# A change to a kernel

A Trainium2 kernel in raw Bass. Each change is traced through the code before it is run; then its result is given, and at the end why.

## The inputs

The reference program's inputs, by name, type and shape:

~~~text
x: float32 [8, 512, 256]
cond_256: float32 [8, 64]
L0_cond_Wd: float32 [128, 256]
L0_cond_bd: float32 [128]
L0_cond_Wu: float32 [256, 128]
L0_cond_bu: float32 [256]
L0_cond_Wdd: float32 [32768, 64]
L0_cond_bdd: float32 [32768]
L0_cond_Wdu: float32 [32768, 64]
L0_cond_bdu: float32 [32768]
L1_cond_norm_w: float32 [256, 64]
L1_cond_up_w: float32 [2048, 256]
L1_cond_down_w: float32 [256, 1024]
L2_cond_weight: float32 [256]
L2_cond_bias: float32 [256]
L2_cond_lin_w: float32 [256, 64]
L2_cond_lin_b: float32 [256]
L3_cond_attn_gamma_w: float32 [256, 64]
L3_cond_attn_beta_w: float32 [256, 64]
L3_cond_W_q: float32 [256, 256]
L3_cond_W_k: float32 [256, 256]
L3_cond_W_v: float32 [256, 256]
L3_cond_W_o: float32 [256, 256]
L3_cond_attn_alpha_w: float32 [256, 64]
L3_cond_ffn_gamma_w: float32 [256, 64]
L3_cond_ffn_beta_w: float32 [256, 64]
L3_cond_gate_w: float32 [1024, 256]
L3_cond_hidden_w: float32 [1024, 256]
L3_cond_out_w: float32 [256, 1024]
L3_cond_out_b: float32 [256]
L3_cond_ffn_alpha_w: float32 [256, 64]
~~~

## The kernel

This version passes the check below. Parts that the changes do not touch are left out, as marked.

~~~python
import numpy as np
import concourse.bass as bass
from concourse import mybir
from contextlib import ExitStack
F32 = mybir.dt.float32
F32R = mybir.dt.float32r
BF16 = mybir.dt.bfloat16
ALU = mybir.AluOpType
ACT = mybir.ActivationFunctionType
AX = mybir.AxisListType
P = 128
NB = 8
L = 512
D = 256
DC = D // P
TT = L // P
# ... lines 17 to 20 left out
NH = 16
DH = D // NH
DMA = 16
ROUND = 12582912.0
V_SCALE, V_AGAMMA, V_ABETA, V_FGAMMA, V_FBETA, NV = range(6)
# ... lines 26 to 38 left out
def column(cvec, v, c, b):
    o = (v * DC + c) * NB + b
# ... lines 41 to 51 left out
def build(nc, x, x_t, cond_block, cond_t, cond_w, wdd_t, wdu_t, base_w, bd, rows, down_t,
          pieces, eye, out, stop_after=9):
    with ExitStack() as whole:
# ... lines 55 to 63 left out
        k.bank = [whole.enter_context(nc.psum_tensor(f"bank{i}", [P, 512], F32))
                  for i in range(8)]
        k.passed = k.sem("passed")
        k.xres = sb("xres", [P, NB, TT * D], F32)
        k.ident = sb("ident", [P, P], F32)
        k.cvec = sb("cvec", [P, NV * DC * NB], F32)
        k.cond = sb("cond", [H, NB], F32)
# ... lines 71 to 73 left out
        with ExitStack() as mlp:
# ... lines 75 to 78 left out
            k.wdb = sb("wdb", [P, NB, DC * BN], F32, mlp)
            k.wub = sb("wub", [P, NB, D], F32, mlp)
# ... lines 81 to 84 left out
            k.b2 = sb("b2", [P, NB, D], F32, mlp)
# ... lines 86 to 102 left out
def prepare(k, stack):
# ... lines 104 to 119 left out
    scratch = nc.dram_tensor("delta_scratch", (2, 2, NB, NC, 4, 512), F32, kind="Internal").ap()
# ... lines 121 to 137 left out
    with nc.Block() as block:
# ... lines 139 to 174 left out
        def _(act):
            act.wait_ge(down_in, DMA)
            act.activation(junk, down, ACT.Abs, accum_out=small[:, 0:1]).then_inc(abs_ready, 1)
            for b in range(NB):
# ... lines 179 to 181 left out
            for c in range(2 * NC):
# ... lines 183 to 187 left out
                act.activation(delta[:, c % NC, :], bank[c % 4][:, :], ACT.Copy)\
                   .then_inc(delta_evac, 1)
                if c % (NC // 2) == NC // 2 - 1:
# ... lines 191 to 193 left out
                    for j in range(4):
                        for half in range(2):
                            r = 32 * j + NB * half
                            act.dma_start(scratch[m, half, :, slots, j, :],
                                          delta[r:r + NB, slots, :])\
# ... lines 199 to 205 left out
                if c in up_at:
                    n = up_at[c]
                    act.wait_ge(up_in[n], DMA)
                    act.activation(part(k.up_hi, n), whole[:, n % 2, :], ACT.Copy)\
# ... lines 210 to 215 left out
        def _(dve):
# ... lines 217 to 227 left out
            link(dve.tensor_scalar(down, down, ROUND, 1.0, ALU.subtract, ALU.min))
# ... lines 229 to 231 left out
            link(dve.tensor_copy(k.cvec[:, :],
                                 bank[4][:, 0:NV * DC * NB]))
            sc = k.cvec[:, V_SCALE * DC * NB:(V_SCALE + 1) * DC * NB]
            link(dve.tensor_scalar_add(sc, sc, 1.0))
            dve.wait_ge(consts_in, 7 * DMA)
            for b in range(NB):
# ... lines 238 to 240 left out
            w_b = row[:, R_WEIGHT, :].unsqueeze(1).to_broadcast([P, NB, D])
            b_b = row[:, R_BIAS, :].unsqueeze(1).to_broadcast([P, NB, D])
            link(dve.tensor_tensor(k.w2[:, :], row[:, R_WEIGHT, :], row[:, R_WEIGHT, :],
                                   ALU.mult))
            dve.wait_ge(tanh_ready, NB)
# ... lines 246 to 252 left out
            for n in range(UPS):
                dve.wait_ge(hi_ready, n + 1)
                if n == UPS - 1:
                    dve.wait_ge(raw_in[0], 2 * DMA)
                    link(dve.scalar_tensor_tensor(
                        k.wdb[:, :, :], k.wdb[:, :, :], 0.1,
                        base[:, 0, :].unsqueeze(1).to_broadcast([P, NB, D]), ALU.mult, ALU.add))
                dve.tensor_tensor(part(k.up_lo, n), whole[:, n % 2, :], part(k.up_hi, n),
                                  ALU.subtract).then_inc(lo_ready, 1)
        @block.tensor
        def _(pe):
# ... lines 264 to 268 left out
            for v in range(NV):
                for c in range(DC):
                    o = (v * DC + c) * NB
                    last = pe.matmul(bank[4][:, o:o + NB], cw[:, v, c * P:(c + 1) * P],
                                     k.cond[:, :], start=True, stop=True)
            last.then_inc(cvec_mm, 1)
            for b in range(NB):
# ... lines 276 to 292 left out
def adapter_and_mlp(k, stack):
# ... lines 294 to 298 left out
    full = sb("full", [P, DC, 2 * P], F32, stack)
    relu = full[:, :, :].rearrange("p c t -> p (c t)")
# ... lines 301 to 337 left out
    LAST = NB - 1
    HP = PC // 2
    assert NB == 2 * NG
# ... lines 341 to 344 left out
    with k.nc.Block() as block:
        @block.sync
        def _(sp):
# ... lines 348 to 366 left out
            with sp.Fori(1, LAST) as b:
# ... lines 368 to 371 left out
            load_weights(LAST)
        @block.tensor
        def _(pe):
# ... lines 375 to 433 left out
            def body(b, first, last, ahead=True):
                for t in range(TT):
                    up(b, t, 0)
                    if t == 1 and not last:
                        adapter_up(b + 1)
                    if not (first and t < 2):
                        down(*((b - 1, t + 2) if t < 2 else (b, t - 2)))
                    if t == 0 and not last:
                        adapter_down(b + 1)
                    up(b, t, 1)
                    if not (first and t == 0):
                        quant_transposes(*((b - 1, 3) if t == 0 else (b, t - 1)))
                    if not last:
                        if t >= 2:
                            norm_transposes(b + 1, t - 2)
# ... lines 449 to 454 left out
            with pe.Fori(1, LAST - 1) as b:
                body(b, False, False)
            body(LAST - 1, False, False, False)
            body(LAST, False, True, False)
            down(LAST, 2)
            quant_transposes(LAST, 3)
            down(LAST, 3)
        @block.scalar
        def _(act):
# ... lines 464 to 475 left out
            def scaled(b, half):
# ... lines 477 to 482 left out
                for c in range(DC):
                    act.activation(full[:, c, :], f[:, c * 2 * P:(c + 1) * 2 * P], ACT.Copy,
                                   scale=column(k.cvec, V_SCALE, c, b))\
# ... lines 486 to 492 left out
            def split_weights(b):
                act.wait_ge(w_in, (b + 1) * DMA)
                act.activation(half_piece(k.wt_hi, b), xt_flat, ACT.Copy).then_inc(wt_hi_ready, 1)
            def copy_quant(b, t):
                act.wait_ge(qt_mm, b * 4 + t + 1)
                wait(act, y_mm, b * 4 + t)
                act.activation(quant_t[:, :, :], qt_view, ACT.Copy).then_inc(qt_ready, 1)
            def body(b, first, last, ahead=True):
                scaled(b, 1)
                if first:
                    split_weights(0)
                for t in range(TT):
                    gelu_of(b, t, 0)
                    if t == 0 and not last:
                        relu_of(b + 1)
                    gelu_of(b, t, 1)
                    if not (first and t == 0):
                        copy_quant(*((b - 1, 3) if t == 0 else (b, t - 1)))
                    if not last:
                        if t == 1:
                            mean_squares(b + 1)
                            split_weights(b + 1)
                        if t == 2:
                            scaled(b + 1, 0)
# ... lines 517 to 520 left out
            with act.Fori(1, LAST - 1) as b:
                body(b, False, False)
            body(LAST - 1, False, False, False)
            body(LAST, False, True, False)
            copy_quant(LAST, 3)
        @block.vector
        def _(dve):
# ... lines 528 to 556 left out
            def split_h(b, half):
                dve.wait_ge(full_ready, b * 4 + 2 * half + 2)
                wait(dve, value_mm, b * 8 + 4 * half - 4)
                dve.tensor_copy(h_hi[:, :, half * 2 * P:(half + 1) * 2 * P], full[:, :, :])\
# ... lines 561 to 568 left out
            def quantise(b, t):
# ... lines 570 to 587 left out
                dve.tensor_scalar(quant[:, :], act_out[:, :], ROUND, 127.0,
                                  ALU.subtract, ALU.min).then_inc(quant_ready, 1)
# ... lines 590 to 603 left out
            def centre(b):
                dve.wait_ge(rstd_ready, b + 1)
                for t in range(TT):
                    part = pick(k.xres, b, slice(t * D, (t + 1) * D))
                    dve.tensor_scalar(part, part, mv[:, t, 0:1], rstd[:, t:t + 1], ALU.subtract,
                                      ALU.mult).then_inc(xc_ready, 1)
            def body(b, first, last, ahead=True):
                split_h(b, 1)
                if first:
                    split_inputs(1)
                for t in range(TT):
                    product(b, t, 0)
                    if t == 2 and not first:
                        centre(b - 1)
                    if not (first and t < 2):
                        add_mlp(*((b - 1, t + 2) if t < 2 else (b, t - 2)))
                    if t == 0 and not last:
                        split_relu(b + 1)
                    if t == 1 and not last:
                        add_adapter(b + 1)
                    product(b, t, 1)
                    quantise(b, t)
                    if not last:
                        if t == 1:
                            normalise(b + 1)
                        if t == 2:
                            split_h(b + 1, 0)
                            if ahead:
                                split_inputs(b + 2)
# ... lines 633 to 639 left out
            with dve.Fori(1, LAST - 1) as b:
                body(b, False, False)
            body(LAST - 1, False, False, False)
            body(LAST, False, True, False)
            add_mlp(LAST, 2)
            add_mlp(LAST, 3)
            centre(LAST)
        @block.gpsimd
        def _(pool):
            def lo(out, value, hi, sem):
                alone(pool, k.passed)
                pool.tensor_tensor(out, value, hi, ALU.subtract)\
# ... lines 652 to 682 left out
            def split_h(b, half):
                pool.wait_ge(hh_ready, b * 2 + half + 1)
                lo(h_lo[:, :, half * 2 * P:(half + 1) * 2 * P], full[:, :, :],
# ... lines 686 to 711 left out
            def body(b, first, last, ahead=True):
                split_h(b, 1)
                if first:
                    rest_weights(0)
                    split_inputs(1)
                if not last:
                    add_bias(b + 1)
                    split_relu(b + 1)
                if not first:
                    norm_scale(b - 1)
                if not last:
                    rms_of(b + 1)
                    rest_weights(b + 1)
                if not last:
                    split_h(b + 1, 0)
                if ahead:
                    split_inputs(b + 2)
                if not first:
                    condition(b - 1)
# ... lines 731 to 736 left out
            with pool.Fori(1, LAST - 1) as b:
                body(b, False, False)
            body(LAST - 1, False, False, False)
            body(LAST, False, True, False)
            norm_scale(LAST)
            condition(LAST)
def transformer(k, stack):
    nc, bank, sb = k.nc, k.bank, k.sb
    STEPS, QUADS = NH * TT, NH // 4
# ... lines 746 to 754 left out
    heads = sb("heads", [P, TT, D], F32, stack)
    split = sb("split", [P, 2, 2 * L], F32, stack)
    xn_a = split[:, 0].rearrange("p (t d) -> p t d", t=TT)
    full_a = split[:, 1].rearrange("p (c t) -> p c t", c=DC)
    act_t = [sb(f"exit_{n}", [P, DC, L], F32R, stack) for n in ("hi", "lo")]
# ... lines 760 to 777 left out
    scratch = nc.dram_tensor("qk_scratch", (NB, 2, 2, 2, P, L), F32, kind="Internal").ap()
    S, ST = bank[0:2], bank[2:4]
    PV, T, M = bank[4], bank[5], bank[6:8]
# ... lines 781 to 785 left out
    a_xt, a_full, a_hi, a_lo = s("a_xt"), s("a_full"), s("a_hi"), s("a_lo")
# ... lines 787 to 796 left out
    cond_ready, alpha_mm, alpha_ready = s("cond_ready"), s("alpha_mm"), s("alpha_ready")
    ab_ready, o_mm, o_hi, o_lo = s("ab_ready"), s("o_mm"), s("o_hi"), s("o_lo")
    wo_mm, wo_scaled, x4_ready = s("wo_mm"), s("wo_scaled"), s("x4_ready")
    c_ms, c_mse, c_rms, c_xn = s("c_ms"), s("c_mse"), s("c_rms"), s("c_xn")
    c_xt, c_full, c_hi, c_lo = s("c_xt"), s("c_full"), s("c_hi"), s("c_lo")
    x4b_ready = s("x4b_ready")
    gate_mm, hid_mm, tanh_ready, silu_ready = s("gate_mm"), s("hid_mm"), s("t_tanh"), s("silu")
    hid_ready, hid_hi, hid_lo = s("hid_ready"), s("hid_hi"), s("hid_lo")
    out_mm, out_scaled, x5_ready, stored = s("out_mm"), s("out_sc"), s("x5_ready"), s("stored")
    LAST = NB - 1
# ... lines 807 to 816 stand in the diff
    def ahead(b, step):
        n = step + LEAD
        return (b + n // STEPS, n % STEPS // 16, n % 16)
    with nc.Block() as block:
        @block.sync
        def _(sp):
            def store_qk(b, n):
                sp.wait_ge(qk_hi, b * 4 + n + 1)
                sp.wait_ge(qk_lo, b * 4 + n + 1)
                dst = scratch[b:b + 1] if isinstance(b, int) else scratch[bass.ds(b, 1)]
                sp.dma_start(dst[:, n // 2, n % 2].rearrange("o h q t -> q (o h) t"),
                             split[:, n % 2].rearrange("q (h t) -> q h t", h=2))\
                  .then_inc(qk_out[n % 2], DMA)
            def load_stacks(b, g):
# ... lines 831 to 833 left out
                wait(sp, st_mm, (b - 1) * STEPS + 16 * g + 16)
                src = scratch[b:b + 1] if isinstance(b, int) else scratch[bass.ds(b, 1)]
                for which, dst, parts in ((0, stack_q, (0, 0, 1)), (1, stack_k, (0, 1, 0))):
                    for a in range(2):
                        for i, hl in enumerate(parts):
                            r = 64 * a + DH * i
                            rows = src[:, which, a, hl, 32 * g:32 * g + 32, :]
# ... lines 841 to 851 left out
            def store_out(b, half):
                sp.wait_ge(x5_ready, b * 2 + half + 1)
# ... lines 854 to 858 left out
            def body(b, entry, attend, leave, leave_before):
                if attend:
                    load_stacks(b, 3)
                if leave_before:
                    store_out(b - 2, 1)
                if attend:
                    store_max(b, 1)
                if entry:
                    for n in range(4):
                        store_qk(b + 1, n)
                    load_stacks(b + 1, 0)
                if attend:
                    store_max(b, 2)
                if entry:
                    load_stacks(b + 1, 1)
                if attend:
                    store_max(b, 3)
                if entry:
                    load_stacks(b + 1, 2)
                if leave:
                    store_out(b - 1, 0)
                if entry:
                    store_max(b + 1, 0)
# ... lines 882 to 892 left out
            with sp.Fori(2, LAST) as b:
                body(b, True, True, True, True)
            body(LAST, False, True, True, True)
            body(NB, False, False, True, True)
            store_out(LAST, 1)
            sp.wait_ge(stored, 2 * NB * DMA)
        @block.tensor
        def _(pe):
            last_use = {}
            def claim(which, taken_by, value):
                wait(pe, *last_use[which])
                last_use[which] = (taken_by, value)
            def transposes(out, src, c, done):
                for t in range(TT):
                    last = pe.transpose(out[:, t * P:(t + 1) * P], src[:, t, c * P:(c + 1) * P],
                                        k.ident[:, :])
# ... lines 909 to 916 stand in the diff
                claim(n % 2, qk_lo, b * 4 + n + 1)
                for c in range(DC):
                    o = n // 2 * 512 + c * 256 + n % 2 * P
                    last = matmul3(pe, M[n % 2][:, :], pair(W, o, P), [x[:, c, :] for x in h_t],
                                   c == 0, c == DC - 1)
                last.then_inc(qk_mm, 1)
            def token_major(out, left, t, o, done):
                for i in range(2):
                    for c in range(DC):
# ... lines 926 to 929 left out
            def project_v(b, i):
                claim(i, vn_ready, b * 2 + i + 1)
                token_major(M[i], h_t, 2 * i, 1024, v_mm)
            def scores(b, g, i):
                j, t = divmod(i, 4)
                n = b * STEPS + 16 * g + i
# ... lines 936 to 942 left out
            def max_transpose(b, g):
                pe.wait_ge(max_ready, b * STEPS + 16 * g + 16)
                claim("T", minus_ready, b * 4 + g + 1)
                pe.transpose(T[0:16, 0:P], maxes[:, g % 2, :], k.ident[:, :])\
                  .then_inc(max_mm, 1)
            def scores_t(b, g, i):
                t, j = divmod(i, 4)
                n = b * STEPS + 16 * g + i
# ... lines 951 to 957 left out
            def weigh_values(b, g, t):
                pe.wait_ge(exp_ready, b * STEPS + 16 * g + 4 * t + 4)
# ... lines 960 to 967 left out
            def head_transposes(b, g):
                pe.wait_ge(ht_ready, b * 4 + g + 1)
                claim("T", heads_ready, b * 4 + g + 1)
                for t in range(TT):
                    last = pe.transpose(T[:, t * P:(t + 1) * P], heads_t[:, t * P:(t + 1) * P],
                                        k.ident[:, :])
                last.then_inc(heads_mm, 1)
            def alpha_rows(b):
                pe.wait_ge(cond_ready, b + 1)
                claim("T", alpha_ready, b + 1)
                pe.matmul(T[:, :], cond_b[:, 0:1].to_broadcast([H, P]), alpha_w[:, :],
# ... lines 979 to 986 stand in the diff
                claim(i, wo_scaled, b * 2 + i + 1)
                token_major(M[i], act_t, 2 * i, 1536, wo_mm)
            def exit_transposes(b, c):
                pe.wait_ge(c_xn, b * 4 + 4)
                claim("T", c_full, b * 2 + c + 1)
                transposes(T, xn_c, c, c_xt)
            def mlp_in(b, half, i, which):
                n = b * 8 + half * 4 + i
                if i == 0 and half == 0:
                    pe.wait_ge(c_hi, b + 1)
                    pe.wait_ge(c_lo, b + 1)
                claim(which, (silu_ready, hid_ready)[which], n + 1)
                for e in range(2):
                    for c in range(DC):
                        o = c * FF + (2 * i + e) * P
                        last = matmul3(pe, M[which][:, e * 2 * P:(e + 1) * 2 * P],
                                       [w[:, G_GATE + which, o:o + P] for w in W],
                                       [x[:, c, half * 2 * P:(half + 1) * 2 * P] for x in act_t],
                                       c == 0, c == DC - 1)
                last.then_inc((gate_mm, hid_mm)[which], 1)
            def mlp_out(b, half, quarter):
                i, part = divmod(quarter, 2)
                if quarter == 0:
                    claim(1, out_scaled, b * 2 + half + 1)
                done = b * 8 + half * 4 + 2 * part + 2
                pe.wait_ge(hid_hi, done)
                pe.wait_ge(hid_lo, done)
                for m in range(4 * part, 4 * part + 4):
                    x = [y[:, m, i * P:(i + 1) * P] for y in hid]
                    last = matmul3(pe, M[1][:, i * D:(i + 1) * D], x,
                                   [w[:, G_OUT, m * D:(m + 1) * D] for w in W],
# ... lines 1018 to 1029 stand in the diff
                    g, i = divmod(step, 16)
                    if attend:
                        scores_t(b, g, i)
                        if entry or step + LEAD < STEPS:
                            scores(*ahead(b, step))
                    if i == 2 and (leave if g == 0 else attend):
                        weigh_values(*((b - 1, 3, 3) if g == 0 else (b, g - 1, 3)))
                    if attend and i in (6, 10, 14):
# ... lines 1038 to 1048 stand in the diff
                            exit_transposes(b - 1, EXIT_T.index(step))
                        name, half, n = unit(step)
                        if name in ("gate", "hidden"):
                            mlp_in(b - 1, half, n, int(name == "hidden"))
                        if name == "out":
                            mlp_out(b - 1, half, n)
                    if entry:
                        if step in ENTRY_T:
                            entry_transposes(b + 1, ENTRY_T.index(step))
                        if step in QK:
# ... lines 1059 to 1065 stand in the diff
            entry_transposes(0, 0)
            entry_transposes(0, 1)
            for n in range(4):
                project_qk(0, n)
            project_v(0, 0)
            project_v(0, 1)
            for n in range(LEAD):
# ... lines 1073 to 1084 stand in the diff
                ms, done, out = ((rms_a, a_ms, junk[:, :]), (rms_c, c_ms, xn_c[:, 0, :]))[which]
                if which == 1:
                    wait(act, hid_ready, b * 8)
                for t in range(TT):
                    if which == 1:
                        act.wait_ge(x4_ready, b * 2 + t // 2 + 1)
                    wait(act, done, b * 4 + t)
                    wait(act, (a_mse, c_mse)[which], b)
                    act.activation(out, pick(k.xres, b, slice(t * D, (t + 1) * D)),
                                   ACT.Square, accum_out=ms[:, 0, t:t + 1]).then_inc(done, 1)
            def modulate(b, c, which):
                if which == 0:
                    act.wait_ge(a_xt, b * 2 + c + 1)
                    wait(act, qk_out[1], b * 2 * DMA)
                    full, done, v = full_a, a_full, V_AGAMMA
                else:
                    act.wait_ge(c_xt, b * 2 + c + 1)
# ... lines 1102 to 1108 stand in the diff
                act.wait_ge(qk_mm, b * 4 + n + 1)
                wait(act, qk_out[n % 2], (b * 2 + n // 2) * DMA)
                act.activation(split[:, n % 2, 0:L].bitcast(F32R), M[n % 2][:, :], ACT.Copy)\
                   .then_inc(qk_hi, 1)
            def copy_v(b, i):
                act.wait_ge(v_mm, b * 2 + i + 1)
                wait(act, v_ready, b)
                act.activation(
                    v_next[:, 2 * i:2 * i + 2, 0:NH * VW]
                    .rearrange("p t (h c) -> p t h c", c=VW)[:, :, :, 0:DH],
                    M[i][:, :].rearrange("p (t h c) -> p t h c", t=2, c=DH), ACT.Copy)\
                   .then_inc(vn_ready, 1)
            def exp(b, g, i):
                t, j = divmod(i, 4)
                act.wait_ge(st_mm, b * STEPS + 16 * g + i + 1)
                if j == 0:
                    wait(act, pv_mm, b * 16 + g * 4 + t - 1)
                act.activation(probs[:, t % 2, j, :], ST[i % 2][:, :], ACT.Exp, scale=DH ** -0.5)\
                   .then_inc(exp_ready, 1)
            def copy_heads(b, g):
                act.wait_ge(pv_mm, b * 16 + g * 4 + 4)
                wait(act, heads_mm, b * 4 + g)
                act.activation(heads_t[:, :], PV[:, :], ACT.Copy).then_inc(ht_ready, 1)
            def copy_alpha(b):
                act.wait_ge(alpha_mm, b + 1)
                wait(act, out_scaled, b * 2)
                act.activation(alpha[:, :, :].rearrange("p a d -> p (a d)"), T[:, :], ACT.Copy)\
                   .then_inc(alpha_ready, 1)
# ... lines 1137 to 1143 stand in the diff
                wait(act, hid_ready, n)
                act.activation(gate, M[0][:, :], ACT.Tanh, scale=0.5).then_inc(tanh_ready, 1)
            def split_hidden(b, half, i):
                n = b * 8 + half * 4 + i
                act.wait_ge(hid_ready, n + 1)
                wait(act, out_mm, b * 2 + half)
                act.activation(hid[0][:, 2 * i:2 * i + 2, :].rearrange("p c t -> p (c t)"),
                               hidden[:, i % 2, :], ACT.Copy).then_inc(hid_hi, 1)
            def body(b, entry, attend, leave):
                for step in range(STEPS):
                    g, i = divmod(step, 16)
                    if attend:
                        exp(b, g, i)
# ... lines 1157 to 1166 stand in the diff
                            modulate(b - 1, EXIT_T.index(step), 1)
                        name, half, n = unit(step - 2)
                        if name == "hidden":
                            split_hidden(b - 1, half, n)
                        name, half, n = unit(step)
                        if name == "gate":
                            tanh(b - 1, half, n)
                    if entry:
                        if step == 0:
                            mean_squares(b + 1, 0)
                        if step in ENTRY_T:
                            modulate(b + 1, ENTRY_T.index(step), 0)
                        if step - 1 in QK:
                            split_qk(b + 1, QK.index(step - 1))
                        if step - 1 in V:
                            copy_v(b + 1, V.index(step - 1))
# ... lines 1183 to 1192 left out
            with act.Fori(2, LAST) as b:
                body(b, True, True, True)
            body(LAST, False, True, True)
            body(NB, False, False, True)
        @block.vector
        def _(dve):
            def normalise(b, which):
                if which == 0:
                    dve.wait_ge(a_rms, b + 1)
                    wait(dve, qk_out[0], b * 2 * DMA)
                    rms, xn, done = rms_a, xn_a, a_xn
                else:
                    dve.wait_ge(c_rms, b + 1)
                    wait(dve, hid_ready, b * 8)
                    wait(dve, x5_ready, b * 2)
# ... lines 1208 to 1211 left out
            def round_full(b, which):
                if which == 0:
                    dve.wait_ge(a_full, b * 2 + 2)
# ... lines 1215 to 1217 left out
                else:
                    dve.wait_ge(c_full, b * 2 + 2)
                    dve.wait_ge(wo_mm, b * 2 + 2)
                    dve.tensor_copy(act_t[0][:, :, :], full_c[:, :, :]).then_inc(c_hi, 1)
            def rest_qk(b, n):
                dve.wait_ge(qk_hi, b * 4 + n + 1)
                dve.tensor_tensor(split[:, n % 2, L:2 * L].bitcast(F32R), M[n % 2][:, :],
                                  split[:, n % 2, 0:L].bitcast(F32R), ALU.subtract)\
# ... lines 1226 to 1230 left out
            def find_max(b, g, i):
                j, t = divmod(i, 4)
                dve.wait_ge(score_mm, b * STEPS + 16 * g + i + 1)
# ... lines 1234 to 1238 left out
            def negate_max(b, g):
                dve.wait_ge(max_mm, b * 4 + g + 1)
                wait(dve, minus_in[g % 2], (b * 2 + g // 2) * 2 * DMA)
                dve.tensor_scalar_mul(minus_max[:, g % 2, :], T[0:16, 0:P], -1.0)\
                   .then_inc(minus_ready, 1)
            def divide_heads(b, g):
                view = T[:, :].rearrange("p (t j r) -> p t j r", t=TT, r=32)
# ... lines 1246 to 1249 left out
                if g == 0:
                    wait(dve, o_mm, b * 2)
                out = heads[:, :, 4 * DH * g:4 * DH * (g + 1)]
                dve.tensor_tensor(out.rearrange("p t (j r) -> p t j r", j=4),
                                  view[:, :, :, 0:DH],
                                  inverse[:, :, :].unsqueeze(3).to_broadcast([P, TT, 4, DH]),
                                  ALU.mult).then_inc(heads_ready, 1)
            def copy_cond(b):
                wait(dve, alpha_mm, b)
                src = k.cond[:, b:b + 1] if isinstance(b, int) else k.cond[:, bass.ds(b, 1)]
# ... lines 1260 to 1266 stand in the diff
                    dve.wait_ge(alpha_ready, b + 1)
                    dve.wait_ge(wo_mm, b * 2 + i + 1)
                    bank_i = M[i]
                    wait(dve, *((x4_ready, b * 2 + 1) if i else (x5_ready, b * 2)))
                else:
                    dve.wait_ge(out_mm, b * 2 + i + 1)
                    bank_i = M[1]
                    wait(dve, *((x5_ready, b * 2 + 1) if i else (x4_ready, b * 2 + 2)))
                dve.tensor_tensor(scaled, bank_i[:, :].rearrange("p (t d) -> p t d", t=2),
                                  alpha[:, which, :].unsqueeze(1).to_broadcast([P, 2, D]),
                                  ALU.mult).then_inc((wo_scaled, out_scaled)[which], 1)
            def silu(b, half, i):
                dve.wait_ge(tanh_ready, b * 8 + half * 4 + i + 1)
                dve.scalar_tensor_tensor(gate, gate, 1.0, M[0][:, :], ALU.add, ALU.mult)\
                   .then_inc(silu_ready, 1)
            def times_hidden(b, half, i):
                n = b * 8 + half * 4 + i
                dve.wait_ge(hid_mm, n + 1)
                dve.wait_ge(silu_ready, n + 1)
                free = n - 1 if half or i else n
                wait(dve, hid_hi, free)
# ... lines 1288 to 1294 stand in the diff
                        find_max(*ahead(b, step))
                    if step == 3 and attend:
# ... lines 1297 to 1302 stand in the diff
                        if step - 1 in OUT_T:
                            rest_o(b - 1, OUT_T.index(step - 1))
                        if step - 1 in WO:
                            scale(b - 1, WO.index(step - 1), 0)
                        if step == 17:
                            normalise(b - 1, 1)
                        if step == EXIT_T[1] + 1:
                            round_full(b - 1, 1)
                        name, half, n = unit(step - 1)
                        if name == "gate":
                            silu(b - 1, half, n)
                        if name == "hidden":
                            times_hidden(b - 1, half, n)
                        if name == "out" and n == 3:
                            scale(b - 1, half, 1)
# ... lines 1318 to 1328 stand in the diff
            normalise(0, 0)
            round_full(0, 0)
            for n in range(4):
                rest_qk(0, n)
            for n in range(LEAD):
# ... lines 1334 to 1345 stand in the diff
                ms, summed, with_eps, done, used = (
                    (rms_a, a_ms, a_mse, a_rms, a_xn), (rms_c, c_ms, c_mse, c_rms, c_xn))[which]
                pool.wait_ge(summed, b * 4 + 4)
                alone(pool, k.passed)
                pool.tensor_scalar(ms[:, 1, :], ms[:, 0, :], 1.0 / D, 1e-6, ALU.mult, ALU.add)\
                    .then_inc(with_eps, 1)
                pool.wait_ge(with_eps, b + 1)
                wait(pool, used, b * 4)
                alone(pool, k.passed)
                pool.tensor_tensor(ms[:, 2, :], ms[:, 1, :], k.mhalf[:, :], ALU.pow)\
                    .then_inc(done, 1)
            def rest(out, value, hi, done):
                alone(pool, k.passed)
                pool.tensor_tensor(out, value, hi, ALU.subtract)\
                    .then_inc(done, 1)
            def bias_row(b):
                pool.wait_ge(alpha_ready, b + 1)
                wait(pool, x4b_ready, b)
                alone(pool, k.passed)
                pool.tensor_tensor(alpha_bias[:, :], alpha[:, 1, :], out_bias[:, :], ALU.mult)\
                    .then_inc(ab_ready, 1)
            def add_scaled(b, i, ready, done):
                pool.wait_ge(ready, b * 2 + i + 1)
                part = pick(k.xres, b, slice(i * 512, i * 512 + 512))
                alone(pool, k.passed)
                pool.tensor_tensor(part, scaled.rearrange("p t d -> p (t d)"), part, ALU.add)\
                    .then_inc(done, 1)
            def add_bias(b):
                pool.wait_ge(ab_ready, b + 1)
                pool.wait_ge(c_xn, b * 4 + 4)
                part = pick(k.xres, b, slice(None)).rearrange("p (t d) -> p t d", t=TT)
                alone(pool, k.passed)
                pool.tensor_tensor(part, part,
                                   alpha_bias[:, :].unsqueeze(1).to_broadcast([P, TT, D]),
                                   ALU.add).then_inc(x4b_ready, 1)
            def rest_hidden(b, half, i):
                pool.wait_ge(hid_hi, b * 8 + half * 4 + i + 1)
# ... lines 1383 to 1397 stand in the diff
                    add_bias(b - 1)
                    pool.wait_ge(c_hi, b)
                    rest(act_t[1][:, :, :], full_c[:, :, :], act_t[0][:, :, :], c_lo)
                    for name, half, n in units:
# ... lines 1402 to 1421 stand in the diff
    arrays = lay_out(inputs)
    nc = bacc.Bacc("TRN2", target_bir_lowering=False, num_devices=1)
    args = [nc.dram_tensor(name, a.shape, mybir.dt.from_np(a.dtype), kind="ExternalInput").ap()
            for name, a in arrays.items()]
    args.append(nc.dram_tensor("out", (NB, L, D), F32, kind="ExternalOutput").ap())
    build(nc, *args)
    result = run_bass_kernel_spmd(nc, [arrays], core_ids=[0])
    return result.results[0]["out"]
def lay_out(inputs):
    g = {name: np.asarray(a) for name, a in inputs.items()}
    w = lambda name: g["L3_cond_" + name]
    cond_t = g["cond_256"].T
    cond_block = np.zeros((P, 32), np.float32)
    cond_block[:H, 0:NB] = cond_t
    cond_block[H:, NB:2 * NB] = cond_t
    cond_w = np.stack([m.T for m in (g["L1_cond_norm_w"], w("attn_gamma_w"), w("attn_beta_w"),
                                     w("ffn_gamma_w"), w("ffn_beta_w"), g["L2_cond_lin_w"],
                                     w("attn_alpha_w"), w("ffn_alpha_w"))], axis=1)
    on_d = lambda m: m.T.reshape(DC, P, -1).transpose(1, 0, 2)
    wdd_t = g["L0_cond_Wdd"].reshape(BN, DC, P, H).transpose(1, 3, 2, 0).reshape(P, -1)
    wdu_t = g["L0_cond_Wdu"].reshape(D, 2, BN // 2, H).transpose(1, 3, 2, 0).reshape(P, -1)
    base_w = np.stack([on_d(g["L0_cond_Wd"]).reshape(P, -1),
                       on_d(g["L0_cond_bdd"].reshape(BN, D)).reshape(P, -1),
                       g["L0_cond_Wu"].T, g["L0_cond_bdu"].reshape(D, BN).T], axis=1)
# ... lines 1446 to 1448 left out
    on_f = lambda m: m.T.reshape(FC, P, D).transpose(1, 0, 2).reshape(P, -1)
    up = on_d(g["L1_cond_up_w"])
    heads = lambda m: m.T.reshape(DC, P, NH // 2, 2, DH).transpose(1, 0, 3, 2, 4).reshape(P, -1)
    qkvo = np.concatenate([heads(w("W_q")), heads(w("W_k")), on_d(w("W_v")).reshape(P, -1),
# ... lines 1453 to 1462 left out
~~~

## The check

Each version is built for the chip and then run in the instruction-level simulator with its race detector on. The run must end, and the outputs must be finite and agree with the reference within bounds. A version can fail by a data race, a semaphore race, a deadlock, NaN or inf, wrong values, a read of memory that it has not written, or a refusal by the build. The simulator fills memory that was never written with NaN and refuses most reads of bytes that still belong to an earlier tile.

## Change 1, to the kernel above

~~~diff
--- before.py
+++ after.py
@@ -807,10 +807,12 @@
     units = [(n, 0, i) for i in range(4) for n in ("gate", "hidden")]
     units += [("out", 0, 0), ("gate", 1, 0)] + [("out", 0, i) for i in range(1, 4)]
     units += [("hidden", 1, 0)] + [(n, 1, i) for i in range(1, 4) for n in ("gate", "hidden")]
-    units += [("out", 1, 0), (None, 0, 0)] + [("out", 1, i) for i in range(1, 4)]
     first_unit = 26
+    OUT_1 = (1, 3, 5, 7)
     ENTRY_T, QK, V = (3, 4), (14, 16, 18, 20), (22, 24)
-    OUT_T, WO, EXIT_T = (8, 9), (11, 12), (19, 22)
+    OUT_T, ALPHA, WO, EXIT_T = (8, 9), 10, (11, 12), (19, 22)
+    T_FILL = (M[0], T)
+    NEGATE = 12
     at_step = {first_unit + u * (STEPS - first_unit) // len(units): u for u in range(len(units))}
     def unit(step):
         return units[at_step[step]] if step in at_step else (None, 0, 0)
@@ -909,8 +911,8 @@
                 last.then_inc(done, 1)
             def entry_transposes(b, c):
                 pe.wait_ge(a_xn, b * 4 + 4)
-                claim(c, a_full, b * 2 + c + 1)
-                transposes(M[c], xn_a, c, a_xt)
+                claim((0, "T")[c], a_full, b * 2 + c + 1)
+                transposes(T_FILL[c], xn_a, c, a_xt)
             def project_qk(b, n):
                 pe.wait_ge(a_hi, b + 1)
                 pe.wait_ge(a_lo, b + 1)
@@ -979,8 +981,8 @@
                           start=True, stop=True).then_inc(alpha_mm, 1)
             def out_transposes(b, c):
                 pe.wait_ge(heads_ready, b * 4 + 4)
-                claim(c, o_lo, b * 2 + c + 1)
-                transposes(M[c], heads, c, o_mm)
+                claim((0, "T")[c], o_lo, b * 2 + c + 1)
+                transposes(T_FILL[c], heads, c, o_mm)
             def project_o(b, i):
                 pe.wait_ge(o_hi, b * 2 + 2)
                 pe.wait_ge(o_lo, b * 2 + 2)
@@ -1018,12 +1020,12 @@
                                    m == 0, m == FC - 1)
                 if quarter == 3:
                     last.then_inc(out_mm, 1)
-            def body(b, entry, attend, leave):
+            def body(b, entry, attend, leave, leave_before):
                 last_use["T"] = (minus_ready, b * 4 + 1) if attend else (heads_ready, b * 4 - 1)
                 if leave:
                     wait(pe, vn_ready, b * 2 + 2 if attend else b * 2)
                     last_use[0] = (silu_ready, (b - 1) * 8)
-                    last_use[1] = (out_scaled, (b - 1) * 2)
+                    last_use[1] = (hid_ready, (b - 1) * 8)
                 elif entry:
                     last_use[0], last_use[1] = (vn_ready, b * 2 + 1), (vn_ready, b * 2 + 2)
                 for step in range(STEPS):
@@ -1038,11 +1040,13 @@
                         weigh_values(b, g, (i - 6) // 4)
                     if i == 5 and (leave if g == 0 else attend):
                         head_transposes(*((b - 1, 3) if g == 0 else (b, g - 1)))
+                    if leave_before and step in OUT_1:
+                        mlp_out(b - 2, 1, OUT_1.index(step))
                     if leave:
-                        if step == 0:
-                            alpha_rows(b - 1)
                         if step in OUT_T:
                             out_transposes(b - 1, OUT_T.index(step))
+                        if step == ALPHA:
+                            alpha_rows(b - 1)
                         if step in WO:
                             project_o(b - 1, WO.index(step))
                         if step in EXIT_T:
@@ -1059,7 +1063,7 @@
                             project_qk(b + 1, QK.index(step))
                         if step in V:
                             project_v(b + 1, V.index(step))
-                    if i == 10 and attend and (entry or g < 3):
+                    if i == NEGATE and attend and (entry or g < 3):
                         max_transpose(*((b, g + 1) if g < 3 else (b + 1, 0)))
             pe.wait_ge(params_in, 2 * DMA)
             last_use["T"] = last_use[0] = last_use[1] = (params_in, 0)
@@ -1073,12 +1077,14 @@
                 scores(0, n // 16, n % 16)
                 if n == 20:
                     max_transpose(0, 0)
-            body(0, True, True, False)
-            body(1, True, True, True)
+            body(0, True, True, False, False)
+            body(1, True, True, True, False)
             with pe.Fori(2, LAST) as b:
-                body(b, True, True, True)
-            body(LAST, False, True, True)
-            body(NB, False, False, True)
+                body(b, True, True, True, True)
+            body(LAST, False, True, True, True)
+            body(NB, False, False, True, True)
+            for quarter in range(4):
+                mlp_out(LAST, 1, quarter)
         @block.scalar
         def _(act):
             def mean_squares(b, which):
@@ -1102,7 +1108,7 @@
                     wait(act, hid_hi, b * 8)
                     wait(act, hid_lo, b * 8)
                     full, done, v = full_c, c_full, V_FGAMMA
-                act.activation(full[:, c, :], (M[c] if which == 0 else T)[:, :], ACT.Identity,
+                act.activation(full[:, c, :], (T_FILL[c] if which == 0 else T)[:, :], ACT.Identity,
                                scale=column(k.cvec, v, c, b),
                                bias=column(k.cvec, v + 1, c, b)).then_inc(done, 1)
             def split_qk(b, n):
@@ -1137,7 +1143,7 @@
             def split_o(b, c):
                 act.wait_ge(o_mm, b * 2 + c + 1)
                 wait(act, hid_mm, b * 8)
-                act.activation(act_t[0][:, c, :], M[c][:, :], ACT.Copy).then_inc(o_hi, 1)
+                act.activation(act_t[0][:, c, :], T_FILL[c][:, :], ACT.Copy).then_inc(o_hi, 1)
             def tanh(b, half, i):
                 n = b * 8 + half * 4 + i
                 act.wait_ge(gate_mm, n + 1)
@@ -1157,10 +1163,10 @@
                     if i == 3 and (leave if g == 0 else attend):
                         copy_heads(*((b - 1, 3) if g == 0 else (b, g - 1)))
                     if leave:
-                        if step == 1:
-                            copy_alpha(b - 1)
                         if step in OUT_T:
                             split_o(b - 1, OUT_T.index(step))
+                        if step == ALPHA:
+                            copy_alpha(b - 1)
                         if step == 14:
                             mean_squares(b - 1, 1)
                         if step in EXIT_T:
@@ -1260,7 +1266,7 @@
                 dve.tensor_copy(cond_b[:, :], src).then_inc(cond_ready, 1)
             def rest_o(b, c):
                 dve.wait_ge(o_hi, b * 2 + c + 1)
-                dve.tensor_tensor(act_t[1][:, c, :], M[c][:, :], act_t[0][:, c, :], ALU.subtract)\
+                dve.tensor_tensor(act_t[1][:, c, :], T_FILL[c][:, :], act_t[0][:, c, :], ALU.subtract)\
                    .then_inc(o_lo, 1)
             def scale(b, i, which):
                 if which == 0:
@@ -1288,7 +1294,7 @@
                 wait(dve, hid_lo, free)
                 dve.scalar_tensor_tensor(hidden[:, i % 2, :], M[1][:, :], 0.5, gate, ALU.mult,
                                          ALU.mult).then_inc(hid_ready, 1)
-            def body(b, entry, attend, leave):
+            def body(b, entry, attend, leave, leave_before):
                 for step in range(STEPS):
                     g, i = divmod(step, 16)
                     if attend and (entry or step + LEAD < STEPS):
@@ -1297,6 +1303,8 @@
                         move_v(b)
                     if i == 6 and (leave if g == 0 else attend):
                         divide_heads(*((b - 1, 3) if g == 0 else (b, g - 1)))
+                    if leave_before and step == OUT_1[3] + 1:
+                        scale(b - 2, 1, 1)
                     if leave:
                         if step == 0:
                             copy_cond(b - 1)
@@ -1318,11 +1326,11 @@
                     if entry:
                         if step == 1:
                             normalise(b + 1, 0)
-                        if step == ENTRY_T[1] + 1:
+                        if step == OUT_1[3] + 1:
                             round_full(b + 1, 0)
                         if step - 1 in QK:
                             rest_qk(b + 1, QK.index(step - 1))
-                    if i == 11 and attend and (entry or g < 3):
+                    if i == NEGATE + 1 and attend and (entry or g < 3):
                         negate_max(*((b, g + 1) if g < 3 else (b + 1, 0)))
             ones = stack_k[:, :, :].bitcast(F32)
             dve.memset(ones, 1.0).then_inc(set_ready, 1)
@@ -1334,12 +1342,13 @@
                 find_max(0, n // 16, n % 16)
                 if n == 20:
                     negate_max(0, 0)
-            body(0, True, True, False)
-            body(1, True, True, True)
+            body(0, True, True, False, False)
+            body(1, True, True, True, False)
             with dve.Fori(2, LAST) as b:
-                body(b, True, True, True)
-            body(LAST, False, True, True)
-            body(NB, False, False, True)
+                body(b, True, True, True, True)
+            body(LAST, False, True, True, True)
+            body(NB, False, False, True, True)
+            scale(LAST, 1, 1)
         @block.gpsimd
         def _(pool):
             def rms(b, which):
@@ -1383,15 +1392,16 @@
                 rest(hid[1][:, 2 * i:2 * i + 2, :].rearrange("p c t -> p (c t)"),
                      hidden[:, i % 2, :],
                      hid[0][:, 2 * i:2 * i + 2, :].rearrange("p c t -> p (c t)"), hid_lo)
-            def body(b, entry, leave):
+            def body(b, entry, leave, leave_before):
                 if entry:
                     rms(b + 1, 0)
-                if leave:
-                    bias_row(b - 1)
+                if leave_before:
+                    add_scaled(b - 2, 1, out_scaled, x5_ready)
                 if entry:
                     pool.wait_ge(a_hi, b + 2)
                     rest(h_t[1], full_a, h_t[0], a_lo)
                 if leave:
+                    bias_row(b - 1)
                     for i in range(2):
                         add_scaled(b - 1, i, wo_scaled, x4_ready)
                     rms(b - 1, 1)
@@ -1402,20 +1412,20 @@
                         if name == "hidden":
                             rest_hidden(b - 1, half, n)
                         if name == "out" and n == 3:
-                            if half == 0:
-                                pool.wait_ge(x4b_ready, b)
+                            pool.wait_ge(x4b_ready, b)
                             add_scaled(b - 1, half, out_scaled, x5_ready)
             pool.memset(v_next[:, :, :], 1.0).then_inc(set_ready, 1)
             pool.wait_ge(params_in, 2 * DMA)
             rms(0, 0)
             pool.wait_ge(a_hi, 1)
             rest(h_t[1], full_a, h_t[0], a_lo)
-            body(0, True, False)
-            body(1, True, True)
+            body(0, True, False, False)
+            body(1, True, True, False)
             with pool.Fori(2, LAST) as b:
-                body(b, True, True)
-            body(LAST, False, True)
-            body(NB, False, True)
+                body(b, True, True, True)
+            body(LAST, False, True, True)
+            body(NB, False, True, True)
+            add_scaled(LAST, 1, out_scaled, x5_ready)
 def kernel(**inputs):
     import concourse.bacc as bacc
     from concourse.bass_utils import run_bass_kernel_spmd
~~~

### Trace

1. The diff in order.
 - `units` loses the five entries after `("hidden", 1, 3)`; `OUT_1`, `ALPHA`, `T_FILL`, `NEGATE` are new. `at_step` depends on `len(units)`.
 - PE: entry and out transposes for c = 1 go to T (bank 5) instead of M[1].
 - PE body: `last_use[1]` starts at `hid_ready`. `mlp_out(b - 2, 1, q)` runs at steps 1, 3, 5, 7 (reads `hid`, writes M[1], waits `hid_hi`/`hid_lo`). `alpha_rows` moves to step 10 and `max_transpose` to i = 12. A tail of four `mlp_out` calls follows.
 - ACT: `modulate` and `split_o` read `T_FILL`; `copy_alpha` moves to step 10. Its body signature does not change.
 - DVE: `rest_o` reads `T_FILL`; `scale(b - 2, 1, 1)` runs at step 8, `round_full` at 8, `negate_max` at i = 13, plus a tail `scale`.
 - Pool: `add_scaled(b - 2, 1, ...)` moves into the next body, `bias_row` moves later, with a tail call.

2. T bank in body b, PE order. Step 4: `entry_transposes(b+1, 1)` claims T after `(minus_ready, b*4+1)`, which is the negation of group (b, 0) done in the previous body. Step 5: `head_transposes(b-1, 3)` waits for `a_full` = (b+1)*2+2. Step 9: out transpose c = 1 waits for `heads_ready`. Step 10: `alpha_rows` waits for `o_lo` = b*2, which the DVE supplies at its step 10 through `rest_o`. Step 12: `max_transpose` waits for `alpha_ready`. Each reader of T signals before the next writer. Can PE step 10 block the DVE? The DVE at step 10 needs the scores of that step, and PE issues them before `alpha_rows`. No cycle there.

3. `alpha` buffer. Does `copy_alpha(b-1)` overwrite rows that `scale(b-2, 1, 1)` still reads? It carries `wait(act, out_scaled, b * 2)` with its own b = b-1, so 2b-2, which is exactly reached by the DVE at step 8. The line closes it.

4. M[1] at the start of a body. The last unit on M[1] is now `("hidden", 1, 3)`, evacuated by `times_hidden`, so `(hid_ready, (b-1)*8)` is the right value: for b = 2, 8 increments from batch 0. The value projection of the previous body is covered by `wait(pe, vn_ready, b * 2 + 2 ...)`. In body 1 the claim value is 0, and the same wait asks for 4, which batches 0 and 1 give.

5. `at_step` with numbers. `STEPS = NH * TT` = 16 * 4 = 64, so `STEPS - first_unit` = 38. Length of `units`: 8 from the first line; 2 + 3 = 5 from the second; 1 + 6 = 7 from the third. Total 20; formerly 5 more, 25. Steps are 26 + u*38//20. First: u = 0 gives 26. Middle: u = 10 gives 26 + 19 = 45. Last: u = 19 gives 722//20 = 36, step 62. The last entry is `("hidden", 1, 3)`. In the earlier version the same u = 19 gave 722//25 = 28, step 54.

6. Who consumes the unit at step 62? PE: `unit(step)`, step 62, issues `mlp_in` for the hidden half, fine. DVE: `unit(step - 1)`, step 63, runs `times_hidden(b-1, 1, 3)`, the last step of the loop, fine. ACT: `name, half, n = unit(step - 2)` followed by `if name == "hidden": split_hidden(b - 1, half, n)`. It would need step 64, but the loop is `for step in range(STEPS)`, whose last value is 63. At steps 0 and 1 the next body evaluates `unit(-2)` and `unit(-1)`, which are absent from `at_step` and give `(None, 0, 0)`.

7. Is `split_hidden(b, 1, 3)` issued elsewhere? ACT's printed body calls it only there, and the diff adds nothing to ACT after its loop; the ACT calls stay `body(b, True, True, True)`. Lines 1183 to 1192 are left out, but they precede the dynamic loop and are unchanged; in the former version all eight splits came from inside the body (the last at step 56), so an additional one there would have over-counted. Therefore batch 0 receives seven increments of `hid_hi`, not eight. The preceding hidden unit, u = 17, is at step 26 + 646//20 = 58, split at step 60, so the other seven occur.

8. Effects on the waiters. Pool in body 1: `for name, half, n in units:` reaches `rest_hidden(0, 1, 3)` and waits for `hid_hi` >= 0 + 4 + 3 + 1 = 8, while the count is 7. PE goes into body 2: step 1, `mlp_out(0, 1, 0)` has part = 0, `done` = 0 + 4 + 0 + 2 = 6, so `hid_hi` is satisfied and Pool has given `hid_lo` = 7. Step 3, quarter 1: `divmod(1, 2)` = (0, 1), `done` = 4 + 2 + 2 = 8. PE waits for `hid_hi` >= 8.

9. Could ACT supply the eighth increment later, from batch 1? The next `split_hidden` is in ACT's body 2. The first hidden unit is u = 1, step 26 + 1 = 27, so ACT must reach step 29. Before that it executes `exp(b, g, i)` at each step, which waits for `st_mm` >= b*64 + step + 1. PE stands in step 3 and has issued `scores_t` only up to step 3, so ACT stops at step 4 waiting for `st_mm` 133 against 132. PE waits for ACT and ACT waits for PE; the cycle does not depend on timing.

10. Remaining places. Moving `max_transpose` to i = 12 and `negate_max` to 13 keeps PE and DVE in matching order, and its maxima are issued no later than before. `normalise(b-1, 1)` waits for `x5_ready` = (b-1)*2, fed by Pool's deferred `add_scaled(b-2, 1)` at the top of its body. The destination `xn_c` is guarded by the waits in `normalise`, and `scaled` by `x5_ready`/`x4_ready` in `scale`. `OUT_1` uses M[1] before `WO`, with `(out_scaled, 2b-2)` claimed in between. None of these shows a fault that precedes the stall. `store_out` partly lies in omitted lines, which are not judged.

11. Weighing. The banks, claims and the alpha buffer hold in the printed lines. The shortened unit list pushes the last hidden unit to step 62, beyond what ACT's two-step lag can reach, so one `hid_hi` increment per batch is lost. The forecast is a hang, certain on every schedule, with PE at step 3 of body 2 and Pool in body 1 both waiting for `hid_hi` 8 that stays at 7.

Verdict before the run: it deadlocks (chance of passing: 3 in 100).

### Result

The version deadlocked.

~~~text
DeadlockException: Deadlock detected!
simulate(): machine quiescent with 5 timeline(s) still parked — deadlock:
  Core 0: ACT waits for PE, PE waits for ACT.
  The program has branches, so an instruction said to be still to come may never run.
  Core 0: ACT is stuck at I-7666 (RegisterAlu, just before kernel.py:1111): a_xt (Sem184) is 6 and must be >= 7. PE I-4918 (Matmult, kernel.py:909) would add 1, but comes 18 instructions after I-4894, where PE is stuck; 1 more instruction would add to it.
  Core 0: PE is stuck at I-4894 (EventSemaphore, just before kernel.py:49): hid_hi (Sem237) is 7 and must be >= 8. ACT I-7949 (Activation, kernel.py:1156) would add 1, but comes 115 instructions after I-7666, where ACT is stuck; 20 more instructions would add to it.
  Core 0: PL is stuck at I-9925 (EventSemaphore, just before kernel.py:1368): hid_hi (Sem237) is 7 and must be >= 8. ACT I-7949 (Activation, kernel.py:1156) would add 1, but comes 115 instructions after I-7666, where ACT is stuck; 20 more instructions would add to it.
  Core 0: SP is stuck at I-10249 (FusedRegOps, just before kernel.py:857): x5_ready (Sem241) is 1 and must be >= 2. PL I-9955 (TensorTensor, kernel.py:1380) would add 1, but comes 13 instructions after I-9925, where PL is stuck; 6 more instructions would add to it.
  Core 0: DVE is stuck at I-10317 (FusedRegOps, just before kernel.py:1216): a_rms (Sem182) is 3 and must be >= 4. PL I-9946 (TensorTensor, kernel.py:1364) would add 1, but comes 9 instructions after I-9925, where PL is stuck.
~~~

## Trying a fix

Steps 5 to 9 of the trace found it: `hid_hi` stays at 7 and must reach 8 for PE and PL, because unit 19 falls on step 62. A repair has to place that unit no later than step 61, where ACT's lag of two ends at 63.

~~~diff
--- before.py
+++ after.py
@@ -814,5 +814,5 @@
     T_FILL = (M[0], T)
     NEGATE = 12
-    at_step = {first_unit + u * (STEPS - first_unit) // len(units): u for u in range(len(units))}
+    at_step = {first_unit + u * (STEPS - 1 - first_unit) // len(units): u for u in range(len(units))}
     def unit(step):
         return units[at_step[step]] if step in at_step else (None, 0, 0)
~~~

With 37 in place of 38, unit 19 falls on 26 + 703//20 = 61, so DVE takes it at 62 and ACT splits it at 63. The 20 steps stay distinct, and all engines read the same table. Closer neighbours, such as 50 and 51, still let DVE finish the hidden unit before ACT's next tanh. The main risk is a second fault in the deferred second half, such as a race over `scaled` or `alpha`, that the stall hid; the printed waits cover those. Chance of passing: 88 in 100.

The patched version passed the check.

The pass confirms that an earlier step for the last hidden unit cures the fault (not run on a chip). The deferred second half of `mlp_out` stays, and the printed lines show no wait added; some units after `first_unit` stand one step earlier. "Has to" is too strong: an ACT split after its step loop would also serve. "All engines" is false: Pool walks `for name, half, n in units:`.

## Why change 1 failed

The rule is that an engine which takes a unit k steps late, inside the same loop, can serve it only if the unit stands at step `STEPS - 1 - k` or earlier. It comes from the code: `unit(step - 2)` inside `for step in range(STEPS)`. Before the change, the five entries behind `("hidden", 1, 3)` kept it early enough. The kernel would hang on a chip too (not run): these are the program's own waits, and the Trainium skill's page on debugging hangs lists unsatisfiable semaphore waits as a cause.

The trace in hindsight. The forecast was right. Steps 5 to 7 decided it, and step 8 names both waiters on `hid_hi` as the message does.

Step 9 is false in one place: "ACT stops at step 4 waiting for `st_mm` 133 against 132". ACT stops in step 3, at `modulate(3, 0, 0)`, with `a_xt` 6 against 7, because PE's `mlp_out` precedes `entry_transposes` in that step. The cycle between PE and ACT stands.

Step 7 leans partly on ACT lines left out before the dynamic loop; the count of 7 in the message settles that doubt. Step 10 leans on omitted lines for the layout of `xn_c` and `scaled`. The deadlock alone did not settle the T-bank, `alpha` and `scaled` orders; the patched version, which keeps them, passed the check with them.

To carry over. When a change alters a list whose length spaces work over a fixed number of steps, recompute the steps of the last entries and add the lag of each engine that takes them: a turn that falls past the end of that engine's loop must be moved earlier or served after the loop.
